# A change to a kernel

A Trainium2 kernel in raw Bass. Each change is traced through the code before it is run; then its result is given, and at the end why.

## The inputs

The reference program's inputs, by name, type and shape:

~~~text
x: float32 [16, 128, 128]
cond_1024: float32 [16, 128]
L0_cond_Wx: float32 [128, 512]
L0_cond_Wh: float32 [128, 512]
L0_cond_b: float32 [512]
L0_attn_W_theta: float32 [32, 128]
L0_attn_W_phi: float32 [32, 128]
L0_attn_W_g: float32 [128, 128]
L0_cond2_Wx: float32 [128, 512]
L0_cond2_Wh: float32 [128, 512]
L0_cond2_b: float32 [512]
L0_ffn_W1: float32 [128, 512]
L0_ffn_b1: float32 [512]
L0_ffn_W2: float32 [512, 128]
L0_ffn_b2: float32 [128]
~~~

## The kernel

This version passes the check below. Parts that the changes do not touch are left out, as marked.

~~~python
import math
from contextlib import ExitStack
import concourse.bass as bass
from concourse import mybir
def build(nc, x, cond, l1_wx, l1_wh, l1_b, w_theta, w_phi, w_g,
          l2_wx, l2_wh, l2_b, f_w1, f_b1, f_w2, f_b2, out):
    f32 = mybir.dt.float32
    bf16 = mybir.dt.bfloat16
    f16 = mybir.dt.float16
    ALU = mybir.AluOpType
    ACT = mybir.ActivationFunctionType
    NB, T, D = x.shape
    H = D
    LAT = w_theta.shape[0]
    P = 128
    CH = P // NB
    NCH = T // CH
    ITER = NCH // 2
    STEPS = 2 * CH
    NJ = f_w1.shape[1] // P
    WARM1 = [0, 0, 0, 0, 1, 3, 1, 3]
    WARM2 = [1, 1, 0, 1, 1, 1, 1, 1]
    GI, GF, GO, GG = range(4)
    GATES = [GF, GG, GI, GO]
# ... lines 25 to 30 stand in the diff
            return ctx.enter_context(nc.sbuf_tensor(name, shape, dt))
        def ps(name):
            return ctx.enter_context(nc.psum_tensor(name, [P, 512], f32))
        def sem(name):
            return ctx.enter_context(nc.semaphore(name))
        x_rows = sb("x_rows", [P, 2, D])
        xT = sb("xT", [P, NCH + 1, P])
        x2T = sb("x2T", [P, NCH + 1, P])
        xin = sb("xin", [P, 2, P])
        xres = sb("xres", [P, 2, P])
        ident = sb("ident", [P, P])
        ones = sb("ones", [P, P])
        wx = [sb(f"wx{n}", [P, 4 * H]) for n in (1, 2)]
        wh = [sb(f"wh{n}", [P, 4 * H]) for n in (1, 2)]
# ... lines 45 to 52 stand in the diff
        w1 = sb("w1", [P, NJ * P])
        w2 = sb("w2", [P, NJ, D])
        b1 = sb("b1", [P, NJ])
        b2 = sb("b2", [P, D])
        fgate = sb("fgate", [P, NB])
        ogate = sb("ogate", [P, NB])
        scan = sb("scan", [P, 98])
        h_hi = sb("h_hi", [P, STEPS, NB], f16)
        h_lo = sb("h_lo", [P, STEPS, NB], f16)
        warm = sb("warm", [P, 1])
        warm_w = sb("warm_w", [P, P], bf16)
        warm_x = sb("warm_x", [P, 512], bf16)
        zeros = sb("zeros", [P, 2 * P], bf16)
        ring = sb("ring", [P, STEPS, NB])
        hist = sb("hist", [P, NCH, P])
        rows = sb("rows", [P, 2, 2 * D])
        rows_t = sb("rows_t", [P, NB, 2 * D])
        rows0 = sb("rows0", [P, D])
        proj_at = sb("proj_at", [P, D])
        queries = sb("queries", [P, 2 * P])
# ... lines 73 to 78 left out
        gibank = [ps("gibank0"), ps("gibank1")]
        fobank = [ps("fobank0"), ps("fobank1")]
        cell = ps("cell")
        bankU, bankV, bankY = ps("bankU"), ps("bankV"), ps("bankY")
        c_scan, tanhc = cell[:, 0:3 * NB], cell[:, 3 * NB:4 * NB]
        c_psum = c_scan.rearrange("p (b k) -> p b k", k=3)[:, :, 2]
# ... lines 85 to 88 left out
        weights2_loaded = sem("weights2_loaded")
        cond_loaded = sem("cond_loaded")
        rows_loaded = [sem("rows_loaded0"), sem("rows_loaded1")]
        x_transposed = sem("x_transposed")
        xT_kept = sem("xT_kept")
# ... lines 94 to 100 left out
        wx_ready = sem("wx_ready")
        wh_ready = sem("wh_ready")
        bias_ready = sem("bias_ready")
        wx1_loaded = sem("wx1_loaded")
        wh1_loaded = sem("wh1_loaded")
        bias1_loaded = sem("bias1_loaded")
        bias2_cleared = sem("bias2_cleared")
        set2_ready = sem("set2_ready")
        h0_kept = sem("h0_kept")
        rows_kept = sem("rows_kept")
        f_ready = [sem("f_ready1"), sem("f_ready2")]
        gi_ready = [sem("gi_ready1"), sem("gi_ready2")]
        o_ready = [sem("o_ready1"), sem("o_ready2")]
        f_done = [sem("f_done1"), sem("f_done2")]
# ... lines 115 to 120 stand in the diff
        lo_ready = [sem("lo_ready1"), sem("lo_ready2")]
        parts_ready = [sem("parts_ready1"), sem("parts_ready2")]
        hist_done = sem("hist_done")
# ... lines 124 to 129 left out
        queries_ready = sem("queries_ready")
        queries_kept = sem("queries_kept")
        scores_ready = sem("scores_ready")
        scores_kept = sem("scores_kept")
# ... lines 134 to 136 left out
        x2_first = sem("x2_first")
        x2_done = sem("x2_done")
        xin_loaded = [sem("xin_loaded0"), sem("xin_loaded1")]
        xres_loaded = [sem("xres_loaded0"), sem("xres_loaded1")]
        x2_projected = sem("x2_projected")
        hidden_ready = sem("hidden_ready")
# ... lines 143 to 146 left out
        y_stored = [sem("y_stored0"), sem("y_stored1")]
        block = ctx.enter_context(nc.Block())
        def gate_cols(g):
# ... lines 150 to 174 stand in the diff
            sp.wait_ge(bias1_cleared, 1)
            sp.dma_start(bias[0][0:1, :], l1_b.unsqueeze(0)).then_inc(bias1_loaded, 16)
            sp.dma_start(cond_rows[:], cond).then_inc(cond_loaded, 16)
            sp.dma_start(x_rows[:, 1, :], x_ctb[1]).then_inc(rows_loaded[1], 16)
            sp.sem_inc(rows_moved[0], 32)
            sp.sem_inc(rows_moved[1], 16)
            def move_rows(c, slot):
                sp.wait_ge(rows_kept, c + 3)
                sp.dma_start(rows_t[c * CH:(c + 1) * CH, :, :], rows[:, slot, :]).then_inc(rows_moved[slot], 16)
            for c in range(NCH):
                if c < NCH - 1:
                    sp.wait_ge(x_transposed, c + 1)
                    sp.dma_start(x_rows[:, c % 2, :], x_ctb[min(c + 2, NCH - 1)]).then_inc(rows_loaded[c % 2], 16)
# ... lines 188 to 190 left out
            sp.sem_inc(y_stored[0], 16)
            sp.sem_inc(y_stored[1], 32)
            for slot in range(2):
                sp.sem_inc(xres_loaded[slot], 16)
                sp.sem_inc(xin_loaded[slot], 16)
            sp.wait_ge(x2_done, NB // 4)
            def bring(i, half):
                c = i * 2 + half
                sp.wait_ge(y_ready, c)
                sp.dma_start(xres[:, half:half + 1, :], x2T[:, bass.ds(c, 1), :]).then_inc(xres_loaded[half], 16)
                sp.wait_ge(x2_projected, c)
                sp.dma_start(xin[:, 1 - half:2 - half, :], x2T[:, bass.ds(c + 1, 1), :]
                             ).then_inc(xin_loaded[1 - half], 16)
            def store(c, slot, count):
                sp.wait_ge(y_copied, count + 1)
                sp.dma_start(out_tb[c], y_sb[:, slot, :]).then_inc(y_stored[slot], 16)
            sp.dma_start(xres[:, 1, :], x2T[:, 1, :]).then_inc(xres_loaded[1], 16)
            store(0, 0, 2)
            with sp.Fori(1, ITER) as i:
# ... lines 210 to 212 left out
                sp.dma_start(out_tb[bass.ds(c1, 1)].rearrange("o t b d -> (o t) b d"), y_sb[:, 1, :]
                             ).then_inc(y_stored[1], 16)
                bring(i, 1)
                c2 = sp.snap(i * 2)
                sp.wait_ge(y_copied, c2 + 3)
                sp.dma_start(out_tb[bass.ds(c2, 1)].rearrange("o t b d -> (o t) b d"), y_sb[:, 0, :]
                             ).then_inc(y_stored[0], 16)
# ... lines 220 to 226 stand in the diff
            pool.wait_ge(ident_ready, 1)
            nc.gpsimd.affine_select(out=ident[:], in_=ident[:], compare_op=ALU.not_equal, fill=1.0, base=0,
                                    pattern=[[-1, P]], channel_multiplier=1).then_inc(ident_ready, 1)
# ... lines 230 to 232 left out
            pool.dma_start(wtp[0:LAT, 1, :], w_phi).then_inc(attn_w_loaded, 16)
            pool.dma_start(wg_rows[:], w_g).then_inc(attn_w_loaded, 16)
            nc.gpsimd.memset(bias[1][:], 0.0).then_inc(bias2_cleared, 1)
# ... lines 236 to 253 stand in the diff
        UP_BANKS = [bankU, cell, gibank[0], fobank[0]]
        @block.tensor
        def _(pe):
            def gate_out(p, g):
                if g in (GF, GO):
                    c0 = P * (g == GO)
                    return fobank[p][:, c0:c0 + P]
                return gibank[p][:, 0:2 * P].rearrange("p (t g b) -> p t g b", g=2, b=NB)[:, :, GINNER.index(g), :]
            def step_out(p, t, g):
                if g in (GF, GO):
                    c0 = P * (g == GO) + NB * t
                    return fobank[p][:, c0:c0 + NB]
                c0 = (2 * t + GINNER.index(g)) * NB
                return gibank[p][:, c0:c0 + NB]
# ... lines 268 to 274 stand in the diff
                                        start=False, stop=False, skip_group_check=True)
# ... lines 276 to 300 stand in the diff
            keep_warm(bankV, 4)
            pe.wait_ge(consts_ready, 2)
            pe.wait_ge(ident_ready, 2)
            pe.wait_ge(rows_loaded[0], 16)
            nc.tensor.transpose(bankU[:, 0:P], x_rows[:, 0, :], ident[:]).then_inc(x_transposed, 1)
# ... lines 306 to 329 stand in the diff
            def score_products(c0, keys, q0, n):
                return nc.tensor.matmul(bankY[:, 2 * P + c0:2 * P + c0 + n], keys, queries[:, q0:q0 + n],
                                        start=True, stop=True)
# ... lines 333 to 367 stand in the diff
            last_keys = ring[:, CH:STEPS, :].rearrange("p t b -> p (t b)")
# ... lines 369 to 383 stand in the diff
                for k in range(2):
                    last = nc.tensor.matmul(OUTER_BANKS[q % len(OUTER_BANKS)][:, P * k:P * k + P],
                                            rows_t[:, 2 * q + k, 0:D], rows_t[:, 2 * q + k, D:2 * D],
                                            start=True, stop=True)
                last.then_inc(outer_ready, 1)
            hist_b = hist[:, 2:NCH, :].rearrange("p c (t b) -> p b (c t)", b=NB)
            LATE = T - STEPS
            def attend_quad(q):
                pe.wait_ge(p_kept, 2 * q + 2)
                if q >= 2:
                    pe.wait_ge(x2_done, q - 1)
                elif q == 1:
                    pe.wait_ge(p_kept, NB // 2)
                for k in range(4):
                    last = nc.tensor.matmul((bankV, bankY)[q % 2][:, LATE * k:LATE * k + LATE],
                                            p_batch[:, 4 * q + k, :],
                                            hist_b[:, 4 * q + k, :], start=True, stop=True)
                last.then_inc(late_attn_ready, 1)
            def ffn_up(half, j, bank=bankU):
                return nc.tensor.matmul(bank[:, P * j:P * j + P],
                                        w1[:, j * P:j * P + P],
                                        ring[:, CH * half:CH * half + CH, :].rearrange("p t b -> p (t b)"),
                                        start=True, stop=True)
            def ffn_down(j):
                return nc.tensor.matmul(bankY[:, 0:D], relu[:, j, :], w2[:, j, :], start=False, stop=(j == NJ - 1))
# ... lines 409 to 415 stand in the diff
                    score_products(0, last_keys, P, P)
                    score_products(P, hist[:, 0, :], P, P).then_inc(scores_ready, 1)
                if s == 1:
                    for g in GATES:
                        bias_gate(1, 1, g)
                if s == 2:
                    pe.wait_ge(scores_kept, NCH + 2)
                    pe.wait_ge(rows0_kept, 1)
                    early_attention(rows[:, 0, D:2 * D], 0, P, P)
                    early_attention(rows0[:], P, P, P).then_inc(early_attn_ready, 1)
                    keep_warm(bankU, 1)
                if s == 3:
                    pe.wait_ge(rows_moved[1], 16 * (ITER + 1))
                    pe.wait_ge(rows_moved[0], 16 * (ITER + 2))
# ... lines 430 to 432 left out
                if s == 4:
                    pe.wait_ge(x2_first, 2)
                if s in (4, 5, 6, 7):
                    last = project_gate(1, 1, GATES[s - 4], x2T[:, 1, :])
                if s == 7:
                    last.then_inc(x2_projected, 1)
# ... lines 439 to 442 left out
                if s == 11:
                    for j in range(NJ):
                        last = ffn_up(0, j)
                    last.then_inc(hidden_ready, 2)
                if s == 12:
                    pe.wait_ge(x2_done, NB // 4)
                    residual(x2T[:, 0, :])
                    for g in GATES:
                        last = project_gate(1, 0, g, x2T[:, 2, :])
                    last.then_inc(x2_projected, 1)
# ... lines 453 to 459 left out
                    ffn_down(3).then_inc(y_ready, 2)
                if s >= 13:
                    keep_warm(bankV, 1 + 2 * (s == 15))
# ... lines 463 to 469 stand in the diff
                            ffn_up(1 - p, j)
                    if t == 1:
                        for j in range(2, 4):
                            last = ffn_up(1 - p, j)
                        last.then_inc(hidden_ready, 1)
# ... lines 475 to 488 left out
                    if t in (2, 3, 6, 7):
                        g = {2: GF, 3: GG, 6: GI, 7: GO}[t]
                        bias_gate(1, 1 - p, g)
                        last = project_gate(1, 1 - p, g, xin[:, 1 - p, :])
                    if t == 7:
                        last.then_inc(x2_projected, 1)
                    keep_warm(bankV, WARM2[t])
            pe.wait_ge(xres_loaded[1], 16 * (ITER + 1))
            pe.wait_ge(y_copied, NCH + 1)
            residual(xres[:, 1, :])
            pe.wait_ge(h_ready[1], T)
            for j in range(NJ):
                ffn_up(1, j, UP_BANKS[j]).then_inc(hidden_ready, 1)
            for j in range(NJ):
                if j % 2 == 0:
                    pe.wait_ge(relu_done, 4 * NCH + 1 + j // 2)
                else:
                    pe.wait_ge(relu_act_done, 1 + j // 2)
                last = ffn_down(j)
            last.then_inc(y_ready, 1)
        @block.scalar
        def _(act):
            act.dma_start(wh[0][:], l1_wh).then_inc(wh1_loaded, 16)
# ... lines 512 to 523 stand in the diff
            nc.scalar.mul(proj[:, 1, :], bankY[:, P:2 * P], 1.0 / H_UNIT).then_inc(rows_kept, 1)
            def step(layer, s, n):
                p, t = s // CH, s % CH
# ... lines 527 to 540 stand in the diff
            def keep_rows(slot, i, c, bank=bankY):
# ... lines 542 to 561 stand in the diff
                if s == 0:
                    act.wait_ge(rows0_ready, 1)
                    nc.scalar.copy(rows0[:], bankU[:, 0:D]).then_inc(rows0_kept, 1)
                if s in (3, 4, 5, 6):
                    for q in (2 * s - 6, 2 * s - 5):
                        act.wait_ge(outer_ready, q + 1)
                        nc.scalar.copy(p_batch[:, 2 * q:2 * q + 2, :].rearrange("p a n -> p (a n)"),
                                       OUTER_BANKS[q % 2][:, 0:2 * D]).then_inc(p_kept, 1)
# ... lines 570 to 572 left out
            for j in (1, 3):
                act.wait_ge(hidden_ready, NCH + 1 + j)
                nc.scalar.activation(relu[:, j, :], UP_BANKS[j][:, P * j:P * j + P], ACT.Relu,
                                     bias=b1[:, j:j + 1]).then_inc(relu_act_done, 1)
        @block.vector
        def _(dve):
            nc.vector.memset(bias[0][:], 0.0).then_inc(bias1_cleared, 1)
            nc.vector.memset(warm_w[:], 1.0)
# ... lines 581 to 601 stand in the diff
            dve.wait_ge(wh_ready, 1)
            split_wh(dve, nc.vector, 0)
            def step(layer, s, n):
                n1 = n + 1
                dve.wait_ge(f_done[layer], n1)
# ... lines 607 to 621 stand in the diff
                nc.vector.tensor_tensor(out=scores[:, 0:n], in0=bankY[:, 2 * P:2 * P + n], in1=same_batch[:, 0:n],
# ... lines 623 to 654 stand in the diff
            dve.sem_inc(relu_done, 4)
            def relu_block(j, bank=bankU):
                nc.vector.tensor_scalar(relu[:, j, :], bank[:, P * j:P * j + P],
                                        b1[:, j:j + 1], 0.0, ALU.add, ALU.max).then_inc(relu_done, 1)
            for s in range(STEPS):
                step(1, s, s)
                if s == 0:
                    dve.wait_ge(scores_ready, NCH + 2)
# ... lines 663 to 674 left out
                if s == 15:
                    dve.wait_ge(y_stored[0], 16)
                    dve.wait_ge(y_ready, 2)
                    nc.vector.tensor_tensor(out=y_sb[:, 0, :], in0=bankY[:, 0:D], in1=b2[:],
                                            op=ALU.add).then_inc(y_copied, 1)
            with dve.Fori(1, ITER) as i:
                for s in range(STEPS):
# ... lines 682 to 691 left out
                    if t == 6:
                        dve.wait_ge(y_stored[1 - p], i * 16 + 16)
                        dve.wait_ge(y_ready, c + 1)
                        nc.vector.tensor_tensor(out=y_sb[:, 1 - p, :], in0=bankY[:, 0:D], in1=b2[:],
                                                op=ALU.add).then_inc(y_copied, 1)
# ... lines 697 to 699 left out
            dve.wait_ge(y_stored[1], 16 * ITER + 16)
            dve.wait_ge(y_ready, NCH + 1)
            nc.vector.tensor_tensor(out=y_sb[:, 1, :], in0=bankY[:, 0:D], in1=b2[:], op=ALU.add).then_inc(y_copied, 1)
# ... lines 703 to 720 left out
~~~

## The check

Each version is built for the chip and then run in the instruction-level simulator with its race detector on. The run must end, and the outputs must be finite and agree with the reference within bounds. A version can fail by a data race, a semaphore race, a deadlock, NaN or inf, wrong values, a read of memory that it has not written, or a refusal by the build. The simulator fills memory that was never written with NaN and refuses most reads of bytes that still belong to an earlier tile. The race detector takes semaphore waits and drains, with what follows from them, as order. Queue order serves between TensorE's matmuls and transposes, except in the row-tile case below; on another engine it does not order a compute instruction's write after an earlier compute instruction's read, whatever the distance. It also counts as data races, when nothing orders them, two engines on one PSUM bank and 32-partition quadrant, reads included; two matmuls from different row tiles of one tiling mode into one bank and quadrant; and two Pool instructions in which different Q7 cores both read or both write the same 16 partitions, the cores being counted from each operand's start partition. A wait on an engine's compute instruction covers its earlier compute instructions. Most reads of SBUF or PSUM bytes last written under another tensor's name are refused, padding included.

## Change 1, to the kernel above

~~~diff
--- before.py
+++ after.py
@@ -25,6 +25,10 @@
     GINNER = [GG, GI]
     H_UNIT = 2.0 ** 15
     SC_OUT = 1.0 / math.sqrt(D)
+    W_UNIT = 2.0 ** 13
+    LEAST = 2.0 ** -40
+    i32 = mybir.dt.int32
+    EXPONENT = 0x7F800000
     ctx = ExitStack()
     with ctx:
         def sb(name, shape, dt=f32):
@@ -45,8 +49,19 @@
         bias = [sb(f"bias{n}", [P, 4 * H]) for n in (1, 2)]
         cond_rows = sb("cond_rows", [NB, H])
         h0 = sb("h0", [P, NB])
-        wh_parts = [sb(f"wh_parts{n}", [P, 3, 4 * H], bf16) for n in (1, 2)]
-        wh_rest = [sb(f"wh_rest{n}", [P, 4 * H]) for n in (1, 2)]
+        h0_scaled = [sb(f"h0_scaled{n}", [P, NB]) for n in (1, 2)]
+        w_most = [sb(f"w_most{n}", [P, 1]) for n in (1, 2)]
+        w_diag = sb("w_diag", [P, P])
+        w_top = sb("w_top", [P, 1])
+        w_pow = sb("w_pow", [P, 1])
+        w_inv = sb("w_inv", [P, 1])
+        units = sb("units", [P, 4])
+        exponent = sb("exponent", [P, 1], i32)
+        scale = [sb(f"scale{n}", [P, 4]) for n in (1, 2)]
+        ones_z = sb("ones_z", [P, P])
+        wh_parts = [sb(f"wh_parts{n}", [P, 2, 4 * H], f16) for n in (1, 2)]
+        wh_rest = sb("wh_rest", [P, 4 * H])
+        whf = [sb(f"whf{n}", [P, H]) for n in (1, 2)]
         wtp = sb("wtp", [P, 2, D])
         wg_rows = sb("wg_rows", [P, D])
         proj = sb("proj", [P, 2, D])
@@ -115,6 +130,14 @@
         gi_done = [sem("gi_done1"), sem("gi_done2")]
         tanh_done = [sem("tanh_done1"), sem("tanh_done2")]
         fc_done = [sem("fc_done1"), sem("fc_done2")]
+        c_cleared = sem("c_cleared")
+        scale_made = [sem("scale_made1"), sem("scale_made2")]
+        top_ready = [sem("top_ready1"), sem("top_ready2")]
+        wh2_loaded = sem("wh2_loaded")
+        units_set = sem("units_set")
+        ring_cleared = sem("ring_cleared")
+        ones_z_ready = sem("ones_z_ready")
+        h0_ready = sem("h0_ready")
         c_ready = [sem("c_ready1"), sem("c_ready2")]
         h_ready = [sem("h_ready1"), sem("h_ready2")]
         hi_ready = [sem("hi_ready1"), sem("hi_ready2")]
@@ -150,25 +173,33 @@
             return slice(g * H, (g + 1) * H)
         x_ctb = x.rearrange("b (c t) d -> c t b d", t=CH)
         out_tb = out.rearrange("b (c t) d -> c t b d", t=CH)
+        def z_of(layer):
+            return scale[layer][:, 0:1]
+        def z_half(layer):
+            return scale[layer][:, 1:2]
+        def w_scale(layer):
+            return scale[layer][:, 2:3]
+        def x_scale(layer):
+            return scale[layer][:, 3:4]
         def split_wh(eng, e, layer):
-            done, w, parts, rest = parts_ready[layer], wh[layer], wh_parts[layer], wh_rest[layer]
-            e.tensor_scalar(parts[:, 0, :], w[:], 1.0 / H_UNIT, None, ALU.mult).then_inc(done, 1)
-            eng.wait_ge(done, 1)
+            done, w, parts = parts_ready[layer], wh[layer], wh_parts[layer]
+            e.tensor_scalar(whf[layer][:], w[:, gate_cols(GF)], w_scale(layer), None, ALU.mult).then_inc(done, 1)
+            e.tensor_scalar(parts[:, 0, :], w[:], w_scale(layer), None, ALU.mult).then_inc(done, 1)
             if layer == 0:
-                e.scalar_tensor_tensor(out=rest[:], in0=w[:], scalar=1.0 / H_UNIT, in1=parts[:, 0, :],
+                eng.wait_ge(done, 2)
+                e.scalar_tensor_tensor(out=parts[:, 1, :], in0=w[:], scalar=w_scale(layer), in1=parts[:, 0, :],
                                        op0=ALU.mult, op1=ALU.subtract).then_inc(done, 1)
             else:
-                e.tensor_scalar(rest[:], w[:], 1.0 / H_UNIT, None, ALU.mult).then_inc(done, 1)
-                eng.wait_ge(done, 2)
-                e.tensor_tensor(out=rest[:], in0=rest[:], in1=parts[:, 0, :], op=ALU.subtract).then_inc(done, 1)
-            eng.wait_ge(done, 2 + layer)
-            e.tensor_copy(parts[:, 1, :], rest[:]).then_inc(done, 1)
-            eng.wait_ge(done, 3 + layer)
-            e.tensor_tensor(out=parts[:, 2, :], in0=rest[:], in1=parts[:, 1, :], op=ALU.subtract).then_inc(done, 1)
-        def start_h(layer):
-            nc.vector.memset(h_hi[:, STEPS - 1, :], 0.0).then_inc(hi_ready[layer], 1)
-            nc.vector.memset(h_lo[:, STEPS - 1, :], 0.0).then_inc(lo_ready[layer], 1)
-            nc.vector.memset(c_psum, 0.0).then_inc(fc_done[layer], 1)
+                e.tensor_scalar(wh_rest[:], w[:], w_scale(layer), None, ALU.mult).then_inc(done, 1)
+                eng.wait_ge(done, 3)
+                e.tensor_tensor(out=parts[:, 1, :], in0=wh_rest[:], in1=parts[:, 0, :],
+                                op=ALU.subtract).then_inc(done, 1)
+        PARTS = [3, 4]
+        def clear_c(layer):
+            nc.vector.memset(c_psum, 0.0).then_inc(c_cleared, 1)
+            nc.vector.wait_ge(c_cleared, layer + 1)
+        def at(eng, value):
+            return value if isinstance(value, int) else eng.snap(value)
         @block.sync
         def _(sp):
             sp.dma_start(x_rows[:, 0, :], x_ctb[0]).then_inc(rows_loaded[0], 16)
@@ -220,7 +251,7 @@
             store(NCH - 1, 1, NCH + 1)
             for slot in range(2):
                 sp.wait_ge(y_stored[slot], 16 * (NCH // 2 + 1 + slot))
-        SET2 = 1 + 3 + 1
+        SET2 = 1 + 1 + 1 + 2 + 2 + 1
         @block.gpsimd
         def _(pool):
             nc.gpsimd.memset(ident[:], 0.0).then_inc(ident_ready, 1)
@@ -236,18 +267,25 @@
             pool.wait_ge(bias2_cleared, 1)
             pool.dma_start(bias[1][0:1, :], l2_b.unsqueeze(0)).then_inc(weights2_loaded, 16)
             pool.dma_start(wx[1][:], l2_wx).then_inc(weights2_loaded, 16)
-            pool.dma_start(wh[1][:], l2_wh).then_inc(weights2_loaded, 16)
+            pool.dma_start(wh[1][:], l2_wh).then_inc(wh2_loaded, 16)
             pool.dma_start(w1[:], f_w1).then_inc(weights2_loaded, 16)
             pool.dma_start(w2[:], f_w2.rearrange("(j p) d -> p j d", p=P)).then_inc(weights2_loaded, 16)
             pool.dma_start(b1[:], f_b1.rearrange("(j p) -> p j", p=P),
                            allow_slow_non_contiguous=True).then_inc(weights2_loaded, 16)
             pool.dma_start(b2[:], f_b2.unsqueeze(0).broadcast_to([P, D])).then_inc(weights2_loaded, 16)
             nc.gpsimd.memset(x2T[:, NCH, :], 0.0).then_inc(set2_ready, 1)
-            pool.wait_ge(weights2_loaded, 112)
-            for w in (wx[1], wh[1], bias[1]):
-                nc.gpsimd.tensor_scalar(w[:, gate_cols(GG)], w[:, gate_cols(GG)], 2.0, None,
+            pool.wait_ge(weights2_loaded, 96)
+            nc.gpsimd.tensor_scalar(w1[:], w1[:], 1.0 / H_UNIT, None, ALU.mult).then_inc(set2_ready, 1)
+            pool.wait_ge(scale_made[1], 1)
+            nc.gpsimd.tensor_scalar(wh[1][:, gate_cols(GG)], wh[1][:, gate_cols(GG)], 2.0, None,
+                                    ALU.mult).then_inc(set2_ready, 1)
+            pool.wait_ge(scale_made[1], 7)
+            for w in (wx[1], bias[1]):
+                nc.gpsimd.tensor_scalar(w[:, 0:3 * H], w[:, 0:3 * H], x_scale(1), None, ALU.mult).then_inc(set2_ready, 1)
+                nc.gpsimd.tensor_scalar(w[:, gate_cols(GG)], w[:, gate_cols(GG)], x_scale(1), 2.0, ALU.mult,
                                         ALU.mult).then_inc(set2_ready, 1)
-            nc.gpsimd.tensor_scalar(w1[:], w1[:], 1.0 / H_UNIT, None, ALU.mult).then_inc(set2_ready, 1)
+            pool.wait_ge(h0_kept, 1)
+            nc.gpsimd.tensor_scalar(h0_scaled[1][:], h0[:], x_scale(1), None, ALU.mult).then_inc(set2_ready, 1)
             pool.wait_ge(set2_ready, SET2)
             split_wh(pool, nc.gpsimd, 1)
         OUTER_BANKS = [bankU, bankY]
@@ -268,7 +306,8 @@
             def moving(tile, g):
                 return tile if g in (GF, GO) else tile.rearrange("p (t b) -> p t b", b=NB)
             def bias_gate(layer, p, g):
-                return nc.tensor.matmul(gate_out(p, g), bias[layer][:, gate_cols(g)], moving(ones[:, :], g),
+                return nc.tensor.matmul(gate_out(p, g), bias[layer][:, gate_cols(g)],
+                                        moving((ones_z, ones)[layer][:, :], g),
                                         start=g in (GF, GG), stop=False, skip_group_check=True)
             def project_gate(layer, p, g, tile):
                 return nc.tensor.matmul(gate_out(p, g), wx[layer][:, gate_cols(g)], moving(tile, g),
@@ -276,25 +315,30 @@
             def keep_warm(bank, n):
                 for _ in range(n):
                     nc.tensor.matmul(bank[:, :], warm_w[:], warm_x[:], start=True, stop=True)
-            def initial(layer):
-                for g in GATES:
-                    nc.tensor.matmul(step_out(0, 0, g), wh[layer][:, gate_cols(g)], h0[:], start=False, stop=True,
-                                     skip_group_check=True)
+            def initial(layer, g):
+                return nc.tensor.matmul(step_out(0, 0, g), wh[layer][:, gate_cols(g)], h0_scaled[layer][:], start=False,
+                                        stop=True, skip_group_check=True)
+            def top_product(layer, out):
+                pe.wait_ge(scale_made[layer], 2)
+                nc.tensor.matmul(out, ones[:], w_diag[:], start=True, stop=True).then_inc(top_ready[layer], 1)
             def step(layer, s, count):
                 p, t = s // CH, s % CH
                 def passes(h, gs):
                     for g in gs:
-                        for part in range(3):
+                        for part in range(2):
                             last = nc.tensor.matmul(step_out(p, t, g), wh_parts[layer][:, part, gate_cols(g)],
                                                     h[:, (s - 1) % STEPS, :],
                                                     start=False, stop=True, skip_group_check=True)
                     return last
+                pe.wait_ge(h_ready[layer], count)
+                nc.tensor.matmul(step_out(p, t, GF), whf[layer][:], ring[:, (s - 1) % STEPS, :],
+                                 start=False, stop=True, skip_group_check=True).then_inc(f_ready[layer], 1)
                 pe.wait_ge(hi_ready[layer], count)
-                passes(h_hi, [GF, GG, GI, GO])
+                passes(h_hi, [GG, GI])
                 pe.wait_ge(lo_ready[layer], count)
-                passes(h_lo, [GF]).then_inc(f_ready[layer], 1)
                 passes(h_lo, [GG, GI]).then_inc(gi_ready[layer], 1)
-                pe.wait_ge(f_done[layer], count)
+                pe.wait_ge(f_done[layer], count + 1)
+                passes(h_hi, [GO])
                 passes(h_lo, [GO]).then_inc(o_ready[layer], 1)
             first_two = hist[:, 0:2, :].rearrange("p c n -> p (c n)")
             pe.wait_ge(consts_ready, 1)
@@ -306,24 +350,36 @@
             pe.wait_ge(batch_ready, 1)
             nc.tensor.matmul(bankY[:, P:2 * P], batch_of[:], batch_of[:], start=True, stop=True)
             keep_warm(bankV, 1)
-            nc.tensor.matmul(bankV[:, 0:2 * P], warm_w[:], zeros[:], start=True, stop=True, skip_group_check=True)
-            pe.wait_ge(bias_ready, 1)
-            for g in GATES:
-                bias_gate(0, 0, g)
             pe.wait_ge(cond_loaded, 16)
             nc.tensor.transpose(bankY[:, 0:NB], cond_rows[:], ident[0:NB, 0:NB]).then_inc(cond_transposed, 1)
-            pe.wait_ge(xT_kept, 1)
-            pe.wait_ge(wx_ready, 1)
-            for g in GATES:
-                project_gate(0, 0, g, xT[:, 0, :])
+            keep_warm(bankV, 2)
+            top_product(0, gibank[1][:, 0:P])
             pe.wait_ge(h0_kept, 1)
-            pe.wait_ge(wh_ready, 1)
-            initial(0)
             pe.wait_ge(attn_w_loaded, 48)
             nc.tensor.matmul(bankY[:, 0:P], wtp[:, 1, :], wtp[:, 0, :], start=True, stop=True)
             nc.tensor.matmul(bankY[:, 2 * P:3 * P], wtp[:, 0, :], wtp[:, 1, :], start=True, stop=True)
             nc.tensor.transpose(bankY[:, P:2 * P], wg_rows[:], ident[:]).then_inc(proj_ready, 1)
-            pe.wait_ge(parts_ready[0], 4)
+            nc.tensor.matmul(bankV[:, 0:2 * P], warm_w[:], zeros[:], start=True, stop=True, skip_group_check=True)
+            pe.wait_ge(bias_ready, 1)
+            pe.wait_ge(ones_z_ready, 1)
+            for g in GATES[0:3]:
+                bias_gate(0, 0, g)
+                if g == GF:
+                    pe.wait_ge(xT_kept, 1)
+                    pe.wait_ge(wx_ready, 1)
+                project_gate(0, 0, g, xT[:, 0, :])
+                if g == GF:
+                    pe.wait_ge(h0_ready, 1)
+                    pe.wait_ge(wh_ready, 1)
+                last = initial(0, g)
+                if g == GF:
+                    last.then_inc(f_ready[0], 1)
+            last.then_inc(gi_ready[0], 1)
+            pe.wait_ge(f_done[0], 1)
+            bias_gate(0, 0, GO)
+            project_gate(0, 0, GO, xT[:, 0, :])
+            initial(0, GO).then_inc(o_ready[0], 1)
+            pe.wait_ge(ring_cleared, 2)
             def row_products(half, bank):
                 nc.tensor.matmul(bank[:, 0:2 * D], ring[:, CH * half:CH * half + CH, :].rearrange("p t b -> p (t b)"),
                                  proj[:].rearrange("p a n -> p (a n)"), start=True, stop=True).then_inc(rows_ready, 1)
@@ -333,35 +389,47 @@
             def early_attention(values, c0, q0, n):
                 return nc.tensor.matmul(bankV[:, q0:q0 + n], values, scores[:, c0:c0 + n],
                                         start=False, stop=True, skip_group_check=True)
-            with pe.Fori(0, ITER) as i:
+            def beside1(i, s):
+                p, t = s // CH, s % CH
+                if t == 0:
+                    pe.wait_ge(rows_loaded[1 - p], i * 16 + 16 * (p + 1))
+                    nc.tensor.transpose(bankU[:, 0:P], x_rows[:, 1 - p, :], ident[:]).then_inc(x_transposed, 1)
+                    pe.wait_ge(rows_kept, i * 2 + (p + 1))
+                    row_products(1 - p, bankY)
+                if t in (0, 1):
+                    for g in (GATES[0:1], GATES[1:])[t]:
+                        bias_gate(0, 1 - p, g)
+                if t == 2:
+                    pe.wait_ge(xT_kept, i * 2 + (p + 2))
+                    nc.tensor.matmul(bankU[:, 0:2 * P], proj_at[:], first_two, start=True, stop=True
+                                     ).then_inc(queries_ready, 1)
+                if t == 4:
+                    pe.wait_ge(queries_kept, i * 2 + (p + 1))
+                    pe.wait_ge(rows_kept, i * 2 + (p + 2))
+                    score_products(0, ring[:, CH * (1 - p):CH * (2 - p), :].rearrange("p t b -> p (t b)"), 0, 2 * P
+                                   ).then_inc(scores_ready, 1)
+                if t in (2, 3):
+                    rhs = xT[:, bass.ds(i * 2 + (p + 1), 1), :].rearrange("p c n -> p (c n)")
+                    for g in (GATES[0:1], GATES[1:])[t - 2]:
+                        project_gate(0, 1 - p, g, rhs)
+                if t == 6:
+                    pe.wait_ge(scores_kept, i * 2 + (p + 1))
+                    early_attention(rows[:, p, D:2 * D], 0, 0, 2 * P)
+                keep_warm(bankU, WARM1[t])
+            for s in range(STEPS):
+                if s > 0:
+                    if s == 1:
+                        pe.wait_ge(parts_ready[0], PARTS[0])
+                    step(0, s, s)
+                if s == 13:
+                    pe.wait_ge(scale_made[1], 3)
+                beside1(0, s)
+                if s == 12:
+                    top_product(1, bankU[:, 2 * P:3 * P])
+            with pe.Fori(1, ITER) as i:
                 for s in range(STEPS):
-                    p, t = s // CH, s % CH
-                    step(0, s, i * STEPS + (s + 1))
-                    if t == 0:
-                        pe.wait_ge(rows_loaded[1 - p], i * 16 + 16 * (p + 1))
-                        nc.tensor.transpose(bankU[:, 0:P], x_rows[:, 1 - p, :], ident[:]).then_inc(x_transposed, 1)
-                        pe.wait_ge(rows_kept, i * 2 + (p + 1))
-                        row_products(1 - p, bankY)
-                    if t in (0, 1):
-                        for g in (GATES[0:1], GATES[1:])[t]:
-                            bias_gate(0, 1 - p, g)
-                    if t == 2:
-                        pe.wait_ge(xT_kept, i * 2 + (p + 2))
-                        nc.tensor.matmul(bankU[:, 0:2 * P], proj_at[:], first_two, start=True, stop=True
-                                         ).then_inc(queries_ready, 1)
-                    if t == 4:
-                        pe.wait_ge(queries_kept, i * 2 + (p + 1))
-                        pe.wait_ge(rows_kept, i * 2 + (p + 2))
-                        score_products(0, ring[:, CH * (1 - p):CH * (2 - p), :].rearrange("p t b -> p (t b)"), 0, 2 * P
-                                       ).then_inc(scores_ready, 1)
-                    if t in (2, 3):
-                        rhs = xT[:, bass.ds(i * 2 + (p + 1), 1), :].rearrange("p c n -> p (c n)")
-                        for g in (GATES[0:1], GATES[1:])[t - 2]:
-                            project_gate(0, 1 - p, g, rhs)
-                    if t == 6:
-                        pe.wait_ge(scores_kept, i * 2 + (p + 1))
-                        early_attention(rows[:, p, D:2 * D], 0, 0, 2 * P)
-                    keep_warm(bankU, WARM1[t])
+                    step(0, s, i * STEPS + s)
+                    beside1(i, s)
             pe.wait_ge(set2_ready, SET2)
             for g in GATES:
                 bias_gate(1, 0, g)
@@ -369,15 +437,19 @@
             pe.wait_ge(h_ready[0], T)
             score_products(0, last_keys, 0, P).then_inc(scores_ready, 1)
             row_products(1, bankU)
-            initial(1)
+            for g in GATES:
+                initial(1, g)
             pe.wait_ge(scores_kept, NCH + 1)
             pe.wait_ge(rows_kept, NCH + 2)
             early_attention(rows[:, 0, D:2 * D], 0, 0, P).then_inc(early_attn_ready, 1)
             pe.wait_ge(x2_first, 1)
-            for g in GATES:
-                last = project_gate(1, 0, g, x2T[:, 0, :])
-            last.then_inc(x2_projected, 1)
-            pe.wait_ge(parts_ready[1], 5)
+            project_gate(1, 0, GF, x2T[:, 0, :]).then_inc(f_ready[1], 1)
+            project_gate(1, 0, GG, x2T[:, 0, :])
+            project_gate(1, 0, GI, x2T[:, 0, :]).then_inc(gi_ready[1], 1)
+            pe.wait_ge(f_done[1], 1)
+            project_gate(1, 0, GO, x2T[:, 0, :]).then_inc(o_ready[1], 1)
+            pe.sem_inc(x2_projected, 1)
+            pe.wait_ge(parts_ready[1], PARTS[1])
             def outer_pair(q):
                 if q >= 2:
                     pe.wait_ge(p_kept, q - 1)
@@ -409,7 +481,8 @@
             def residual(x2):
                 return nc.tensor.matmul(bankY[:, 0:D], x2, ident[:], start=True, stop=False)
             for s in range(STEPS):
-                step(1, s, s + 1)
+                if s > 0:
+                    step(1, s, s)
                 if s == 0:
                     nc.tensor.matmul(bankU[:, 0:D], hist[:, 0, :], proj[:, 1, :], start=True, stop=True
                                      ).then_inc(rows0_ready, 1)
@@ -463,7 +536,7 @@
             with pe.Fori(1, ITER) as i:
                 for s in range(STEPS):
                     p, t = s // CH, s % CH
-                    step(1, s, i * STEPS + (s + 1))
+                    step(1, s, i * STEPS + s)
                     c = i * 2 + p
                     if t == 0:
                         for j in range(2):
@@ -512,12 +585,13 @@
             act.dma_start(wx[0][:], l1_wx).then_inc(wx1_loaded, 16)
             act.wait_ge(ident_ready, 2)
             nc.scalar.activation(warm[:], ident[:, 0:1], ACT.Sigmoid)
-            act.wait_ge(x_transposed, 1)
-            nc.scalar.copy(xT[:, 0, :], bankU[:, 0:P]).then_inc(xT_kept, 1)
             act.wait_ge(cond_transposed, 1)
             nc.scalar.copy(h0[:], bankY[:, 0:NB])
             nc.scalar.copy(same_batch[:].rearrange("p (c n) -> p c n", c=2),
                            bankY[:, P:2 * P].unsqueeze(1).broadcast_to([P, 2, P])).then_inc(h0_kept, 1)
+            act.wait_ge(scale_made[0], 7)
+            act.wait_ge(x_transposed, 1)
+            nc.scalar.mul(xT[:, 0, :], bankU[:, 0:P], x_scale(0)).then_inc(xT_kept, 1)
             act.wait_ge(proj_ready, 1)
             nc.scalar.mul(proj[:, 0, :], bankY[:, 0:P], SC_OUT / H_UNIT ** 2)
             nc.scalar.mul(proj_at[:], bankY[:, 2 * P:3 * P], SC_OUT / H_UNIT ** 2)
@@ -527,14 +601,14 @@
                 n1 = n + 1
                 act.wait_ge(f_ready[layer], n1)
                 nc.scalar.activation(fgate[:], fobank[p][:, NB * t:NB * t + NB],
-                                     ACT.Sigmoid).then_inc(f_done[layer], 1)
+                                     ACT.Sigmoid, scale=z_of(layer)).then_inc(f_done[layer], 1)
                 act.wait_ge(gi_ready[layer], n1)
                 nc.scalar.activation(gi_slots,
                                      gibank[p][:, 2 * NB * t:2 * NB * (t + 1)].rearrange("p (g b) -> p g b", g=2),
-                                     ACT.Tanh, scale=0.5).then_inc(gi_done[layer], 1)
+                                     ACT.Tanh, scale=z_half(layer)).then_inc(gi_done[layer], 1)
                 act.wait_ge(o_ready[layer], n1)
                 nc.scalar.activation(ogate[:], fobank[p][:, P + NB * t:P + NB * t + NB],
-                                     ACT.Sigmoid).then_inc(tanh_done[layer], 1)
+                                     ACT.Sigmoid, scale=z_of(layer)).then_inc(tanh_done[layer], 1)
                 act.wait_ge(c_ready[layer], n1)
                 nc.scalar.activation(tanhc, c_psum, ACT.Tanh,
                                      scale=0.5).then_inc(tanh_done[layer], 1)
@@ -542,20 +616,26 @@
                 act.wait_ge(rows_moved[slot], i * 16 + 16)
                 act.wait_ge(rows_ready, c + 1)
                 nc.scalar.copy(rows[:, slot, :], bank[:, 0:2 * D]).then_inc(rows_kept, 1)
-            with act.Fori(0, ITER) as i:
+            def beside1(i, s):
+                p, t = s // CH, s % CH
+                if t == 1:
+                    c = at(act, i * 2 + (p + 1))
+                    act.wait_ge(x_transposed, i * 2 + (p + 2))
+                    nc.scalar.mul(xT[:, bass.ds(c, 1), :].rearrange("p c n -> p (c n)"),
+                                  bankU[:, 0:P], x_scale(0)).then_inc(xT_kept, 1)
+                if t == 2:
+                    keep_rows(p, i, i * 2 + p)
+                if t == 3:
+                    act.wait_ge(queries_ready, i * 2 + (p + 1))
+                    nc.scalar.copy(queries[:], bankU[:, 0:2 * P]).then_inc(queries_kept, 1)
+            for s in range(STEPS):
+                step(0, s, s)
+                beside1(0, s)
+            with act.Fori(1, ITER) as i:
                 for s in range(STEPS):
                     step(0, s, i * STEPS + s)
-                    p, t = s // CH, s % CH
-                    if t == 1:
-                        c = act.snap(i * 2 + (p + 1))
-                        act.wait_ge(x_transposed, i * 2 + (p + 2))
-                        nc.scalar.copy(xT[:, bass.ds(c, 1), :].rearrange("p c n -> p (c n)"),
-                                       bankU[:, 0:P]).then_inc(xT_kept, 1)
-                    if t == 2:
-                        keep_rows(p, i, i * 2 + p)
-                    if t == 3:
-                        act.wait_ge(queries_ready, i * 2 + (p + 1))
-                        nc.scalar.copy(queries[:], bankU[:, 0:2 * P]).then_inc(queries_kept, 1)
+                    beside1(i, s)
+            act.wait_ge(scale_made[1], 7)
             keep_rows(0, ITER, NCH, bankU)
             for s in range(STEPS):
                 step(1, s, s)
@@ -581,21 +661,55 @@
             nc.vector.memset(warm_x[:], 1.0).then_inc(consts_ready, 1)
             nc.vector.memset(ones[:], 1.0)
             nc.vector.memset(zeros[:], 0.0).then_inc(consts_ready, 1)
-            nc.vector.memset(ring[:, CH:STEPS, :], 0.0)
-            nc.vector.memset(hist[:, 0:2, :], 0.0)
+            nc.vector.memset(ring[:, CH:STEPS, :], 0.0).then_inc(ring_cleared, 1)
+            nc.vector.memset(hist[:, 0:2, :], 0.0).then_inc(ring_cleared, 1)
+            for k, unit in enumerate((1.0 / (W_UNIT * H_UNIT), 0.5 / (W_UNIT * H_UNIT),
+                                     0.5 * W_UNIT, 0.5 * W_UNIT * H_UNIT)):
+                nc.vector.memset(units[:, k:k + 1], unit).then_inc(units_set, 1)
+            nc.vector.memset(exponent[:], EXPONENT).then_inc(units_set, 1)
             dve.wait_ge(ident_ready, 2)
             nc.vector.tensor_copy(batch_of[:].rearrange("p (t b) -> p t b", b=NB),
                                   ident[0:NB, 0:NB].unsqueeze(1).broadcast_to([NB, CH, NB])).then_inc(batch_ready, 1)
             nc.vector.memset(scan[:], 1.0).then_inc(scan_set, 1)
             dve.wait_ge(scan_set, 1)
             nc.vector.memset(scan_mul.rearrange("p (b k) -> p b k", k=3)[:, :, 0], 0.0).then_inc(scan_set, 1)
-            start_h(0)
+            clear_c(0)
+            def most_of(layer, loaded):
+                dve.wait_ge(loaded, 16)
+                nc.vector.tensor_reduce(w_most[layer][:], wh[layer][:], axis=mybir.AxisListType.X, op=ALU.max,
+                                        apply_absolute_value=True).then_inc(scale_made[layer], 1)
+            def spread_most(layer):
+                dve.wait_ge(scale_made[layer], 1)
+                nc.vector.tensor_scalar(w_diag[:], ident[:], w_most[layer][:], LEAST, ALU.mult,
+                                        ALU.max).then_inc(scale_made[layer], 1)
+            def scale_from(layer, top):
+                dve.wait_ge(top_ready[layer], 1)
+                nc.vector.tensor_reduce(w_top[:], top, axis=mybir.AxisListType.X, op=ALU.max
+                                        ).then_inc(scale_made[layer], 1)
+                dve.wait_ge(scale_made[layer], 3)
+                nc.vector.tensor_tensor(out=w_pow[:].bitcast(i32), in0=w_top[:].bitcast(i32), in1=exponent[:],
+                                        op=ALU.bitwise_and).then_inc(scale_made[layer], 1)
+                dve.wait_ge(scale_made[layer], 4)
+                nc.vector.tensor_scalar(scale[layer][:, 0:2], units[:, 0:2], w_pow[:], None,
+                                        ALU.mult).then_inc(scale_made[layer], 1)
+                nc.vector.tensor_tensor(out=w_inv[:].bitcast(i32), in0=w_pow[:].bitcast(i32), in1=exponent[:],
+                                        op=ALU.bitwise_xor).then_inc(scale_made[layer], 1)
+                dve.wait_ge(scale_made[layer], 6)
+                nc.vector.tensor_scalar(scale[layer][:, 2:4], units[:, 2:4], w_inv[:], None,
+                                        ALU.mult).then_inc(scale_made[layer], 1)
+            dve.wait_ge(units_set, 5)
+            most_of(0, wh1_loaded)
+            spread_most(0)
+            nc.vector.tensor_scalar(wh[0][:, gate_cols(GG)], wh[0][:, gate_cols(GG)], 2.0, None,
+                                    ALU.mult).then_inc(wh_ready, 1)
+            scale_from(0, gibank[1][:, 0:P])
+            dve.wait_ge(scale_made[0], 7)
+            nc.vector.tensor_scalar(ones_z[:], ones[:], x_scale(0), None, ALU.mult).then_inc(ones_z_ready, 1)
             dve.wait_ge(bias1_loaded, 16)
             nc.vector.tensor_scalar(bias[0][:, gate_cols(GG)], bias[0][:, gate_cols(GG)], 2.0, None,
                                     ALU.mult).then_inc(bias_ready, 1)
-            dve.wait_ge(wh1_loaded, 16)
-            nc.vector.tensor_scalar(wh[0][:, gate_cols(GG)], wh[0][:, gate_cols(GG)], 2.0, None,
-                                    ALU.mult).then_inc(wh_ready, 1)
+            dve.wait_ge(h0_kept, 1)
+            nc.vector.tensor_scalar(h0_scaled[0][:], h0[:], x_scale(0), None, ALU.mult).then_inc(h0_ready, 1)
             dve.wait_ge(wx1_loaded, 16)
             nc.vector.tensor_scalar(wx[0][:, gate_cols(GG)], wx[0][:, gate_cols(GG)], 2.0, None,
                                     ALU.mult).then_inc(wx_ready, 1)
@@ -607,15 +721,15 @@
                 nc.vector.tensor_tensor(out=fc_slots, in0=fgate[:], in1=c_psum,
                                         op=ALU.mult).then_inc(fc_done[layer], 1)
                 dve.wait_ge(gi_done[layer], n1)
-                dve.wait_ge(fc_done[layer], n + 2)
+                dve.wait_ge(fc_done[layer], n1)
                 nc.vector.tensor_tensor_scan(out=c_scan, data0=scan_mul, data1=scan_add, initial=0.0,
                                              op0=ALU.mult, op1=ALU.add).then_inc(c_ready[layer], 1)
                 dve.wait_ge(tanh_done[layer], n * 2 + 2)
+                nc.vector.scalar_tensor_tensor(out=ring[:, s, :], in0=tanhc, scalar=H_UNIT, in1=ogate[:],
+                                               op0=ALU.mult, op1=ALU.mult).then_inc(h_ready[layer], 1)
                 nc.vector.scalar_tensor_tensor(out=h_hi[:, s, :], in0=tanhc, scalar=H_UNIT, in1=ogate[:],
                                                op0=ALU.mult, op1=ALU.mult).then_inc(hi_ready[layer], 1)
-                nc.vector.scalar_tensor_tensor(out=ring[:, s, :], in0=tanhc, scalar=H_UNIT, in1=ogate[:],
-                                               op0=ALU.mult, op1=ALU.mult).then_inc(h_ready[layer], 1)
-                dve.wait_ge(h_ready[layer], n1)
+                dve.wait_ge(hi_ready[layer], n1)
                 nc.vector.tensor_tensor(out=h_lo[:, s, :], in0=ring[:, s, :], in1=h_hi[:, s, :],
                                         op=ALU.subtract).then_inc(lo_ready[layer], 1)
             def keep_scores(n):
@@ -623,32 +737,45 @@
                                         op=ALU.mult).then_inc(scores_kept, 1)
             def early_x2(c):
                 dve.wait_ge(early_attn_ready, c + 1)
-                nc.vector.tensor_tensor(out=x2T[:, c, :], in0=bankV[:, P * c:P * c + P], in1=xT[:, c, :],
-                                        op=ALU.add).then_inc(x2_first, 1)
-            with dve.Fori(0, ITER) as i:
+                nc.vector.scalar_tensor_tensor(out=x2T[:, c, :], in0=xT[:, c, :], scalar=z_of(0),
+                                               in1=bankV[:, P * c:P * c + P], op0=ALU.mult, op1=ALU.add
+                                               ).then_inc(x2_first, 1)
+            def beside1(i, s):
+                p, t = s // CH, s % CH
+                if t == 5:
+                    dve.wait_ge(scores_ready, i * 2 + (p + 1))
+                    keep_scores(2 * P)
+                if t == CH - 1:
+                    c = at(dve, i * 2 + p)
+                    nc.vector.tensor_copy(hist[:, bass.ds(c, 1), :].rearrange("p c n -> p (c n)"),
+                                          ring[:, CH * p:CH * p + CH, :].rearrange("p t b -> p (t b)")
+                                          ).then_inc(hist_done, 1)
+            for s in range(STEPS):
+                step(0, s, s)
+                beside1(0, s)
+                if s == 8:
+                    most_of(1, wh2_loaded)
+                if s == 9:
+                    spread_most(1)
+                if s == 12:
+                    scale_from(1, bankU[:, 2 * P:3 * P])
+            with dve.Fori(1, ITER) as i:
                 for s in range(STEPS):
                     step(0, s, i * STEPS + s)
-                    p, t = s // CH, s % CH
-                    if t == 5:
-                        dve.wait_ge(scores_ready, i * 2 + (p + 1))
-                        keep_scores(2 * P)
-                    if t == CH - 1:
-                        c = dve.snap(i * 2 + p)
-                        nc.vector.tensor_copy(hist[:, bass.ds(c, 1), :].rearrange("p c n -> p (c n)"),
-                                              ring[:, CH * p:CH * p + CH, :].rearrange("p t b -> p (t b)")
-                                              ).then_inc(hist_done, 1)
+                    beside1(i, s)
             dve.wait_ge(scores_ready, NCH + 1)
             keep_scores(P)
-            dve.wait_ge(lo_ready[0], T + 1)
-            start_h(1)
+            dve.wait_ge(lo_ready[0], T)
+            clear_c(1)
             early_x2(0)
             dve.wait_ge(set2_ready, SET2)
             def late_x2(q):
                 dve.wait_ge(late_attn_ready, q + 1)
-                nc.vector.tensor_tensor(out=late(x2T)[:, 4 * q:4 * q + 4],
-                                        in0=(bankV, bankY)[q % 2][:, 0:4 * (T - STEPS)].rearrange(
-                                            "p (b c t) -> p b c t", b=4, t=CH),
-                                        in1=late(xT)[:, 4 * q:4 * q + 4], op=ALU.add).then_inc(x2_done, 1)
+                nc.vector.scalar_tensor_tensor(out=late(x2T)[:, 4 * q:4 * q + 4],
+                                               in0=late(xT)[:, 4 * q:4 * q + 4], scalar=z_of(0),
+                                               in1=(bankV, bankY)[q % 2][:, 0:4 * (T - STEPS)].rearrange(
+                                                   "p (b c t) -> p b c t", b=4, t=CH),
+                                               op0=ALU.mult, op1=ALU.add).then_inc(x2_done, 1)
             def late(tile):
                 return tile[:, 2:NCH, :].rearrange("p c (t b) -> p b c t", b=NB)
             dve.sem_inc(y_copied, 2)
~~~

### Trace

1. Hunks in diff order.
- Constants `W_UNIT`, `LEAST`, `EXPONENT`, `i32`.
- SBUF: `h0_scaled`, `w_most`, `w_diag`, `w_top`, `w_pow`, `w_inv`, `units`, `exponent`, `scale`, `ones_z`, `whf` added; `wh_parts` becomes two f16 parts; one `wh_rest`.
- New semaphores, `scale_made`, `top_ready`, `wh2_loaded` among them.
- `split_wh` rewritten, `PARTS = [3, 4]`, `clear_c` replaces `start_h`.
- Pool: `SET2` becomes 8, scaling of layer-2 weights.
- PE: `initial` per gate, `top_product`, `step` with an fp32 forget product on `ring`, new prologue, first loop trip peeled, layer-2 start.
- ACT: scaled activations and xT, peeled loop.
- DVE: scale computation, step order, `x2T` through `scalar_tensor_tensor`, peeled loop.

2. Scale arithmetic. `w_top` has biased exponent E = 127+e. The AND with 0x7F800000 gives 2^e. The XOR gives exponent 255−E, that is 2^(1−e). With `0.5 * W_UNIT`, `w_scale` = 2^13/2^e; `x_scale` = 2^28/2^e; `z_of` = 2^e/2^28. The weights are below 2^(e+1), so scaled below 2^14, and the doubled GG columns below 2^15: inside f16. Hidden state times `H_UNIT` is at most 2^15. Bias, x, h0 and recurrent terms all carry 2^28/2^e: layer 1 through `ones_z`, scaled xT and `h0_scaled[0]`, layer 2 through scaled `wx[1]`, `bias[1]` and `h0_scaled[1]`. The activations undo it. `EXPONENT` is 255·2^23, exact in fp32 and below 2^31, and bitwise operations pass raw bits.

3. Counts of `scale_made`. reduce 1, `w_diag` 2, `w_top` 3, AND 4, scale[0:2] 5, XOR 6, scale[2:4] 7. The waits 1, 2, 3, 4, 6, 7 match. Could layer 2 overwrite shared `w_diag` or `w_inv` early? DVE passed `dve.wait_ge(top_ready[0], 1)` and `dve.wait_ge(scale_made[0], 7)`, so both earlier readers are done. `units_set` counts 4+1 = 5.

4. Pool. Loads on `weights2_loaded`: bias, wx, w1, w2, b1, b2 = 96. `set2_ready`: memset 1, w1 2, wh GG 3, wx two 5, bias two 7, h0 8 = `SET2`. Is wh[1] doubled while DVE reduces it? `pool.wait_ge(scale_made[1], 1)` follows that reduce, which itself waited for `wh2_loaded` 16. The two bias/wx instructions touch disjoint columns and all start at partition 0, so each core keeps its own partitions.

5. `split_wh`. Layer 0: whf 1, part0 2, part1 3. Layer 1: whf 1, part0 2, rest 3, part1 4. Each subtract follows a wait that covers its inputs. PE waits 3 before step 1 and 4 before layer 2 steps.

6. PE prologue order. `top_product(0, gibank[1][:, 0:P])` needs `scale_made[0]` 2, which needs only `wh1_loaded` and the identity. ACT makes `h0_kept` before it waits for `scale_made[0]` 7, and DVE gets 7 from `top_ready`; no cycle. bankU with the first transpose stays until ACT's scaled copy: PE passes `xT_kept` 1 before beside1 writes bankU. bankY is rewritten after `h0_kept`. bankV is zeroed after the warm-ups. gibank[1] is next written after `ones_z_ready`, which DVE issues after its read finished.

7. First step. fobank[0] starts with GF's bias, which clears the bank's bits; GO's columns come later with `start=False` and therefore overwrite first. PE writes GO only after `pe.wait_ge(f_done[0], 1)`, so ACT's GF read does not meet a PE write. gibank[0] is signalled after GI. `f_ready`, `gi_ready`, `o_ready` all reach 1.

8. Step counts. s=1: `h_ready` 1, `f_ready` becomes 2, ACT n1=2, then `f_done` 2 = count+1. i=1, s=0: count 16, slot 15, `f_done` 17. Last: count T−1, waits reach T. The old memset increments of hi/lo are gone and the counts dropped by one; DVE ends with `lo_ready` T, and `fc_done` n1 matches one increment a step.

9. WAR inside a step. Forget products write fobank after `h_ready`, which needs `tanh_done`, hence ACT's earlier O read. Can ogate be rewritten while `h_hi` still reads it? `o_ready` follows `lo_ready`, and lo follows `hi_ready`. fgate: DVE waited `fc_done` before h. tanhc: ACT waits `c_ready`, issued after DVE passed `hi_ready`. The lo subtract's wait on `hi_ready` also covers the preceding ring write on that engine, which answers the Trainium skill's warning that the VectorE drain does not make a same-engine read safe.

10. Layer-2 scale beside layer 1. PE at s=12: queries were copied (`queries_kept` 2), one warm-up fills bankU, then the product into columns 2P to 3P. DVE reads it at its s=12. PE's next bankU write is s=13's warm-ups, after `scale_made[1]` 3. ACT's accesses to bankU at t=1 and t=3 lie outside. DVE waiting for `top_ready` does not block PE: step 12's products need only DVE's step 11.

11. Layer-2 start. Gates GF, GG, GI, then `f_done[1]` 1, then GO. Does `pe.sem_inc(x2_projected, 1)` lose completion, since the sequencer may run ahead? It stands for reads of x2T chunk 0, which no printed instruction rewrites; the next increment, on s=7's matmul, covers earlier PE work. Totals remain 1, 2, 3. ACT waits `scale_made[1]` 7 before layer 2.

12. `ring_cleared` 2 closes zero reads of ring and hist. `at` passes integers in the peeled trip. ring, `h_hi`, `h_lo` reuse is 16 steps apart with PE and DVE waits between.

13. `late_x2` moved to `scalar_tensor_tensor` with a [P,1] pointer and one PSUM input, allowed. Its view has free dims b, c, t. The Trainium skill ties three 3-D patterns to the layout without immediates and does not say what this instruction carries. Steps are c 128 and t 16×8 = 128 in `x2T` and `xT`, so c and t can merge to two dims there. Whether the builder does that is not printed; this stays a residual doubt. `early_x2` is flat.

14. Space: `wh_parts` and `wh_rest` shrink by more than the additions.

15. Weighing. No unordered access, missing count or scale mismatch was found. The riskiest new access is the top product in bankU between warm-ups, closed by `pe.wait_ge(scale_made[1], 3)`. The remaining risk is a build refusal of the operand shape in step 13. A pass is expected.

Verdict before the run: it passes the check (chance of passing: 77 in 100).

### Result

The version failed with a data race.

~~~text
PsumBankConflict: PSUM bank conflict (core 0): PE WRITE(cell) and the earlier DVE READ(cell) both use PSUM bank 4, partitions 0-31, and nothing orders them: the earlier instruction is DVE instruction #1433 and engine PE is only synchronized with DVE instructions through #1432.
Prior Instruction I-3422 : DVE TensorScalarPtr out=[dt.float16@h_hi_set+240:[[256, 128], [1, 16]]] in=[dt.float32@cell_set+48:[[512, 128], [1, 16]], 32768, dt.float32@ogate_set:[[16, 128], [1, 16]]] op0=AluOpType.mult reverse0=False op1=AluOpType.mult reverse1=False apply_transpose=False is_tensor_scalar_addr=False is_scalar_tensor_tensor=True is_tensor_tensor_scan=False negate_second_output=False  update:S[hi_ready2]++1
Current Instruction I-1738 :  PE Matmult out=[dt.float32@cell_set+128:[[512, 128], [1, 128]]] in=[dt.float32@ring_set+128:[[256, 128], [1, 128]], dt.float32@w1_set+128:[[512, 128], [1, 128]]] start_tensor_calc=True stop_tensor_calc=True tile_size=(128, 128) tile_position=(0, 0)  update:S[hidden_ready]++1
~~~

## Trying a fix

The PE write starts at `cell` column 128 and reads `ring` from 128 and `w1` from 128: it is the closing `ffn_up(1, j, UP_BANKS[j])` at j = 1. The DVE read starts at column 48, which is `tanhc` (3 * NB), and writes `h_hi` at 240, slot 15: the last step's high half, #1433. PE knows DVE only through #1432, the `ring` write that brings `h_ready[1]` to T. Before the change `h_hi` came first, so `pe.wait_ge(h_ready[1], T)` covered both readers of `cell`. The change put the `ring` write first and left this wait as it was. PE needs an edge from the second read. `hi_ready[1]` also reaches T, once per step, and covers the earlier `ring` write. The other printed waits on `h_ready` precede no PE write to `cell`.

~~~diff
--- before.py
+++ after.py
@@ -570,5 +570,5 @@
             pe.wait_ge(y_copied, NCH + 1)
             residual(xres[:, 1, :])
-            pe.wait_ge(h_ready[1], T)
+            pe.wait_ge(hi_ready[1], T)
             for j in range(NJ):
                 ffn_up(1, j, UP_BANKS[j]).then_inc(hidden_ready, 1)
~~~

The new wait passes only after the last `h_hi` instruction, so both reads of `tanhc` and the `ring` write precede all four closing products. Layer 2 makes STEPS + (ITER - 1) * STEPS = T increments of `hi_ready[1]`, and none depends on these products, so no deadlock arises. The low half touches SBUF only. A fault later in the closing part or a wrong value could still show, but most of the kernel has already run. Chance of passing: 91 in 100.

The patched version passed the check.

The run confirms that the wait on `hi_ready[1]` reaches T and that no second fault lay behind the first; the patched version was not run on a chip. The patch cures the fault and keeps the new step order. It orders slightly more than the rule asks: the j = 0 product in `bankU`, which does not touch `cell`, now also waits for the last `h_hi` write. The printed code shows no other place to mend.

## Why change 1 failed

The deciding rule is that no two engines may use one PSUM bank and 32-partition quadrant unordered, even at different columns. It is in the check and in the Trainium skill's page "PSUM — Partial Sum Buffer", which says that the hardware does not arbitrate and raises `PSUM_COLLISION`. If the accesses overlap in time, a chip is harmed too; that overlap was not run.

Before the change `pe.wait_ge(h_ready[1], T)` protected these accesses together with the order of the two DVE instructions: a wait on an engine's compute instruction covers its earlier compute instructions.

The trace in hindsight. Step 9 listed the hazards of the swapped order inside `step` only: ogate, fgate, tanhc against ACT, and the `lo` subtract. It never asked which waits outside `step` had relied on `h_ready` being raised by the last reader of `tanhc`. Step 8 checked only that the counts match ("waits reach T"), not which instructions each wait covers.

No step visited the unchanged tail, where the wait stands before the products into `UP_BANKS`. The tail, `UP_BANKS`, the line that places `tanhc` in `cell` and the hunk that reorders the two writes are all printed.

Step 15's "No unordered access" was therefore false, and it named the product in bankU as the riskiest new access. The operand doubt in step 13 did not materialise: the patched version, with the same operands, built and passed. Step 10 took care over bankU, but the same bank check was not applied to `cell`.

To carry over. When a change swaps two instructions that use the same PSUM bank and each raise a semaphore, check every wait on the semaphore that is now raised first, unchanged code included, for a following access to that bank and quadrant by another engine that nothing else orders.
